# A change to a kernel

A Trainium2 kernel in raw Bass. Each change is traced through the code before it is run; then its result is given, and at the end why.

## The inputs

From the reference program:

~~~python
kernel_name = 'mk_recurrent_d4_jaxref_r8_f5cb34'
~~~

The reference program's inputs, by name, type and shape:

~~~text
L0_attn_X: float32 [2, 1024, 128]
L0_attn_Wq: float32 [2048, 128]
L0_attn_Wk: float32 [2048, 128]
L0_attn_Wv: float32 [2048, 128]
L0_attn_Wo: float32 [128, 2048]
L0_attn_lambda_q1: float32 [8, 128]
L0_attn_lambda_k1: float32 [8, 128]
L0_attn_lambda_q2: float32 [8, 128]
L0_attn_lambda_k2: float32 [8, 128]
L0_attn_rms_scale: float32 [256]
L0_ffn_w1_w: float32 [512, 128]
L0_ffn_w1_s: float32 [512]
L0_ffn_w2_w: float32 [512, 128]
L0_ffn_w2_s: float32 [512]
L0_ffn_h1_w: float32 [512, 512]
L0_ffn_h1_s: float32 [512]
L0_ffn_h2_w: float32 [512, 512]
L0_ffn_h2_s: float32 [512]
L0_ffn_w3_w: float32 [128, 512]
L0_ffn_w3_s: float32 [128]
L1_attn_W_qkv: float32 [384, 128]
L1_attn_W_o: float32 [128, 128]
L1_ffn_gate_w: float32 [8, 128]
L1_ffn_expert_w1: float32 [8, 128, 256]
L1_ffn_expert_w2: float32 [8, 256, 128]
L1_ffn_ln_gamma: float32 [128]
L1_ffn_ln_beta: float32 [128]
L2_attn_attn_circuit_params: float32 [16, 8]
L2_attn_ffn_circuit_params: float32 [16]
L2_attn_w1: float32 [512, 16]
L2_attn_b1: float32 [512]
L2_attn_w2: float32 [128, 512]
L2_attn_b2: float32 [128]
L2_attn_gamma1: float32 [128]
L2_attn_beta1: float32 [128]
L2_attn_gamma2: float32 [128]
L2_attn_beta2: float32 [128]
L2_ffn_gate_w: float32 [16, 128]
L2_ffn_Wg: float32 [16, 512, 128]
L2_ffn_Wu: float32 [16, 512, 128]
L2_ffn_Wd: float32 [16, 128, 512]
L2_ffn_Sg: float32 [256, 128]
L2_ffn_Su: float32 [256, 128]
L2_ffn_Sd: float32 [128, 256]
L3_attn_W1: float32 [128, 384]
L3_attn_b1: float32 [384]
L3_attn_W2: float32 [128, 128]
L3_attn_b2: float32 [128]
L3_ffn_kernel: float32 [128, 128]
L3_ffn_bias: float32 [128]
L3_ffn_a: float32 [128, 16]
L3_ffn_b: float32 [16, 128]
~~~

## The kernel

This version passes the check below. Parts that the changes do not touch are left out, as marked.

~~~python
import math
from contextlib import ExitStack
import numpy as np
import concourse.bass as bass
from concourse import mybir
F32 = mybir.dt.float32
F32R = mybir.dt.float32r
BF16 = mybir.dt.bfloat16
U32 = mybir.dt.uint32
I32 = mybir.dt.int32
ALU = mybir.AluOpType
ACT = mybir.ActivationFunctionType
AX = mybir.AxisListType
ADD, SUB, MUL, MAX, MIN = ALU.add, ALU.subtract, ALU.mult, ALU.max, ALU.min
T = 2048
# ... lines 16 to 23 left out
class Prog:
# ... lines 25 to 31 left out
    def op(self, e, fn, *after):
        t = Tok(e)
        self.q[e].append((fn, self._flat(after) + self.floor[e], t, False))
        self.floor[e] = []
        self.last[e] = t
        for d in self.q[e][-1][1]:
            d.used = True
        return t
# ... lines 40 to 62 left out
    def emit(self, nc, ctx):
        sems = {e: ctx.enter_context(nc.semaphore("s_" + e)) for e in self.ENGINES}
# ... lines 65 to 72 left out
        for e, d in self.dmas.items():
            for n, t in enumerate(d):
# ... lines 75 to 100 left out
        self.free = []
class Ring:
    def __init__(self, aps):
        self.slots = [Slot(a) for a in aps]
        self.n = 0
    def next(self):
        s = self.slots[self.n % len(self.slots)]
        self.n += 1
        return s
# ... lines 110 to 139 left out
def build(nc, A, out, dbg=None):
    P = Prog()
    ctx = ExitStack()
    with ctx:
        uses = {}
        def sb(name, shape, dt=F32, where=None):
            uses[name] = uses.get(name, 0) + 1
            if uses[name] > 1:
                name = f"{name}_{uses[name]}"
            return (where or ctx).enter_context(nc.sbuf_tensor(name, shape, dt))
        PS = ctx.enter_context(nc.psum_tensor("PS", [128, 8, 512], F32))
        def bank(b, n=1):
            return PS[:, b:b + n, :].rearrange("p b c -> p (b c)")
# ... lines 153 to 155 left out
        t_c = P.dma("sp", lambda e: e.dma_start(C[:, :], A["consts"][:, 0:ncol]))
        X = sb("X", [128, NT, 128])
        t_x = P.dma("sp", lambda e: e.dma_start(X[:, :, :], A["L0_attn_X"].rearrange("b (n p) d -> p (b n) d", p=128)))
        def cst(k, rows=slice(0, 128)):
# ... lines 160 to 167 left out
        XNT = sb("XNT", [128, T])
# ... lines 169 to 171 left out
        def dve(fn, *after):
            return P.op("dve", fn, *after)
# ... lines 174 to 179 left out
        def copy(e, o, i, *after):
            if e == "act":
                return P.op("act", lambda g: g.activation(o, i, ACT.Copy), *after)
            return P.op(e, lambda g: g.tensor_copy(o, i), *after)
        def tt(e, o, a, b, op, *after):
            return P.op(e, lambda g: g.tensor_tensor(o, a, b, op), *after)
        def ts(e, o, a, s1, s2, op0, op1, *after):
            if s2 is None:
                return P.op(e, lambda g: g.tensor_scalar(o, a, s1, None, op0), *after)
            return P.op(e, lambda g: g.tensor_scalar(o, a, s1, s2, op0, op1), *after)
# ... lines 190 to 194 left out
        def mm(o, l, r, start, stop, *after, skip=False):
            return P.op("pe", lambda g: g.matmul(o, l, r, start=start, stop=stop, skip_group_check=skip), *after)
# ... lines 197 to 203 left out
        def mm3(o, l, r, start, stop, *after):
            mm(o, l[0], r[0], start, False, *after)
            mm(o, l[0], r[1], False, False)
            return mm(o, l[1], r[0], False, stop)
# ... lines 208 to 210 left out
        def stats(src, mean, var, *after):
# ... lines 212 to 217 left out
            a2 = ts("dve", mean, mean, 0.5, None, MUL, None, a)
            b2 = tt("dve", d, d, d, MUL, b)
            b3 = ts("dve", d, d, 0.25, None, MUL, None, b2)
            return stt(var, var, 1.0 / 128, d, MUL, ADD, c, b3, a2)
        def norm(src, dst, *after):
# ... lines 223 to 225 left out
            return [ts("dve", dst[:, i, :], src[:, i, :], mean[:, i:i + 1], r[:, i:i + 1], SUB, MUL, b)
                    for i in range(NT)]
        def to_T(src, toks, banks, sink):
            ring = Ring([bank(b) for b in banks])
# ... lines 230 to 234 left out
        def layer0():
            with ExitStack() as L:
                H, S2 = 8, 1.0 / math.sqrt(128)
                LI = 0.8 - 0.6 * math.exp(-0.3)
                xh, xl = sb("xh", [128, T], F32R, L), sb("xl", [128, T], F32R, L)
                lam_q = XNT[:, :].rearrange("p (i n) -> p i n", i=2)
# ... lines 241 to 244 left out
                tl = [P.dma("sp", lambda e, i=i, n=n: e.dma_start(
                    lam[i], A[n].rearrange("(o h) d -> o (h d)", o=1).to_broadcast([128, 1024])))
                    for i, n in enumerate(("L0_attn_lambda_q1", "L0_attn_lambda_k1", "L0_attn_lambda_q2", "L0_attn_lambda_k2"))]
                tn = norm(X, XN, t_x)
                xt = []
                def sink(c, ps, t):
                    cs = slice(512 * c, 512 * c + 512)
                    r = split(ps, xh[:, cs], xl[:, cs], t)
# ... lines 253 to 260 left out
                t_lam = ts("dve", nlam, nlam, -LI, None, ADD, None, d)
                ST = sb("ST", [128, T], F32, L)
# ... lines 263 to 268 left out
        def attn0(K, H, S2, LI, xh, xl, xt, nlam, t_lam, ST):
# ... lines 270 to 276 left out
            E = [XNT[:, :].rearrange("p (j c) -> p j c", j=2), G[:, :, :].rearrange("p (j n) d -> p j (n d)", j=2)]
# ... lines 278 to 285 left out
            S = [Slot(bank(0, 2)), Slot(bank(2, 2))]
            TB = Ring([bank(4), bank(5)])
            OB = Slot(bank(6)[:, 0:256])
            PJ = Slot(bank(7))
# ... lines 290 to 293 left out
            t_r = P.dma("sp", lambda e: e.dma_start(rms[:, :], A["L0_attn_rms_scale"].rearrange("(c p) -> p c", p=128),
                                                    allow_slow_non_contiguous=True))
            rms_t = ts("dve", rms[:, :], rms[:, :], 1.0 - LI, None, MUL, None, t_r)
            units = [(b, h) for b in range(2) for h in range(H)]
            loads, wo_loads, wdone, wodone = {}, {}, {}, {}
            def load_w(u):
                h = units[u][1]
                loads[u] = [P.dma("sp", lambda e, n=n, i=i: e.dma_start(wraw[:, u % 2, i, :], A[n][:, h * 256:h * 256 + 256]),
                                  wdone.get(u - 2)) for i, n in enumerate(("WqT", "WkT", "WvT"))]
            def load_wo(u):
                h = units[u][1]
                wo_loads[u] = P.dma("sp", lambda e: e.dma_start(
                    woraw[:, u % 2, :, :], A["WoT"][h * 256:h * 256 + 256, :].rearrange("(c p) d -> p c d", p=128)), wodone.get(u - 2))
# ... lines 307 to 313 left out
            PB.slots = [PJ, TB.slots[0], TB.slots[1]]
# ... lines 315 to 323 left out
            def out_weights(u):
                wr = woraw[:, u % 2, :, :]
                c = [ts("pool", woraw[:, u % 2, c, :], woraw[:, u % 2, c, :], rms[:, c:c + 1], None, MUL, None, wo_loads[u], rms_t)
# ... lines 327 to 333 left out
            def project(u, wi, half, ck):
# ... lines 335 to 337 left out
                cs = slice(x0 + 512 * ck, x0 + 512 * ck + 512)
                ws = slice(128 * half, 128 * half + 128)
                t = mm3(s.ap, (wh[:, wi, ws], wl[:, wi, ws]), (xh[:, cs], xl[:, cs]), True, True, w_t[u], xt, s.free)
                o = slice(512 * ck, 512 * ck + 512)
# ... lines 342 to 350 left out
            def values(u, k2):
                x0 = 1024 * units[u][0]
                s = take()
                for kt in (2 * k2, 2 * k2 + 1):
                    cs = slice(x0 + 128 * kt, x0 + 128 * kt + 128)
                    t = mm3(s.ap[:, 256 * (kt % 2):256 * (kt % 2) + 256], (xh[:, cs], xl[:, cs]), (wh[:, 2, :], wl[:, 2, :]), True, True,
# ... lines 357 to 370 left out
            def scores(g, half, beside):
# ... lines 372 to 382 left out
                m = dve(lambda e: e.tensor_reduce(nm[:, half, i:i + 1], s.ap, AX.X, MAX, negate=True), t)
# ... lines 384 to 404 left out
            def turn(g, g4):
# ... lines 406 to 411 left out
                cs = slice(512 * g4, 512 * g4 + 512)
                hi, lo = dth[:, g % 2, cs], dtl[:, g % 2, cs]
# ... lines 414 to 419 left out
            def av(g, hf):
                u, i = divmod(g, 8)
                for kt in range(4 * hf, 4 * hf + 4):
                    cs = slice(128 * kt, 128 * kt + 128)
                    t = mm3(OB.ap, (dth[:, g % 2, cs], dtl[:, g % 2, cs]), (vh[:, kt, :], vl[:, kt, :]),
# ... lines 425 to 437 left out
            def factors(u):
                s1, a_, b_ = ss[:, u % 2, 0, :], sc[:, 3, :], sc[:, 4, :]
                a = tt("pool", a_, s1, s1, MUL, f_t[8 * u + 7])
                a = ts("pool", a_, a_, 1e-5, None, MUL, None, a)
                b = ts("pool", b_, sc[:, 9 + u % 2, :], 1.0 / 256, None, MUL, None, f_t[8 * u + 7])
# ... lines 443 to 448 left out
            def turn_out(u, i2):
# ... lines 450 to 458 left out
                at = slice(256 * (i2 % 2), 256 * (i2 % 2) + 256)
# ... lines 460 to 464 left out
            def out_proj(u, ck):
                b, h = units[u]
                cs = slice(0, 512)
                take()
                ot = [ot_t[u, 2 * ck], ot_t[u, 2 * ck + 1]]
                mm3(PJ.ap, (woh[:, 0, :], wol[:, 0, :]), (oth[:, 0, cs], otl[:, 0, cs]), True, False, wo_t[u], ot, PJ.free)
                t = mm3(PJ.ap, (woh[:, 1, :], wol[:, 1, :]), (oth[:, 1, cs], otl[:, 1, cs]), False, True)
# ... lines 472 to 545 left out
        def ffn0(K, xh, xl, ST):
# ... lines 547 to 553 left out
            def col(name, n):
                v = sb("c" + name, [128, n], F32, K)
                return v, P.dma("sp", lambda e: e.dma_start(v[:, :], A[name].rearrange("(c p) -> p c", p=128),
                                                            allow_slow_non_contiguous=True))
            (w1h, w1l), t1 = wload("w1", [128, 512], A["w1T"])
            (w2h, w2l), t2 = wload("w2", [128, 512], A["w2T"])
            (g1h, g1l), t3 = wload("g1", [128, 4, 512], A["h1T"].rearrange("(c p) n -> p c n", p=128))
            (g2h, g2l), t4 = wload("g2", [128, 4, 512], A["h2T"].rearrange("(c p) n -> p c n", p=128))
            (w3h, w3l), t5 = wload("w3", [128, 4, 128], A["w3T"].rearrange("(c p) n -> p c n", p=128))
# ... lines 563 to 570 left out
            R = Ring([bank(i) for i in range(8)])
# ... lines 572 to 574 left out
            for c in range(4):
                cs = slice(512 * c, 512 * c + 512)
# ... lines 577 to 584 left out
                for m in range(4):
                    ms = slice(128 * m, 128 * m + 128)
                    pa, pb_ = R.next(), R.next()
                    a = mm3(pa.ap, (w1h[:, ms], w1l[:, ms]), (xh[:, cs], xl[:, cs]), True, True, t1, pa.free)
                    bb = mm3(pb_.ap, (w2h[:, ms], w2l[:, ms]), (xh[:, cs], xl[:, cs]), True, True, t2, pb_.free)
                    tm = tmp.next()
                    s_ = fn(tm.ap, pa.ap, ACT.Silu, s1[:, m:m + 1], 0.0, a, d1, tm.free)
                    pa.free = [s_]
                    v = stt(tm.ap, pb_.ap, s2[:, m:m + 1], tm.ap, MUL, MUL, bb, s_, d2)
                    pb_.free = [v]
                    put(0, m, v, tm)
                for j, (gh, gl), sv, dd, tw in ((0, (g1h, g1l), s3, d3, t3), (1, (g2h, g2l), s4, d4, t4)):
                    hh, hl = hb[b][j]
                    for m in range(4):
                        ms = slice(128 * m, 128 * m + 128)
                        pa = R.next()
# ... lines 601 to 604 left out
                        s_ = fn(tm.ap, pa.ap, ACT.Gelu, sv[:, m:m + 1], 0.0, a, dd, tm.free)
                        pa.free = [s_]
                        put(j + 1, m, s_, tm)
                    hfree[b][j] = a
                hh, hl = hb[b][2]
                pa = R.next()
# ... lines 611 to 615 left out
                s_ = fn(g_.ap, pa.ap, ACT.Silu, s5[:, 0:1], 0.0, a, d5, g_.free)
                pa.free = [s_]
                p_ = tt("dve", ST[:, cs], ST[:, cs], g_.ap, MUL, s_)
                g_.free = [p_]
                pb_ = R.next()
# ... lines 621 to 626 left out
        def load(tile, src, *after, slow=False):
            return P.dma("sp", lambda e: e.dma_start(tile, src, allow_slow_non_contiguous=slow), *after)
        def bcast_rows(K, name, n):
            v = sb("b_" + name, [128, n], F32, K)
            return v[:, :], load(v[:, :], A[name].rearrange("(o n) -> o n", o=1).to_broadcast([128, n]))
        def prep(K, xh, xl):
            tn = norm(X, XN, t_x)
            xt, xf = [], []
            def sink(c, ps, t):
                cs = slice(512 * c, 512 * c + 512)
                w = copy("act", XNT[:, cs], ps, t)
                a = copy("act", xh[:, cs], ps, t)
                b = tt("dve", xl[:, cs], XNT[:, cs], f(xh[:, cs]), SUB, a, w)
                xt.extend([a, b])
                xf.append(w)
                return [w, a]
            to_T(XN, tn, (0, 1, 2, 3), sink)
            return xt, xf, tn
# ... lines 645 to 650 left out
        def wsplit2(K, name, shape, src, eng="pool"):
            raw = sb("r_" + name, shape, F32, K)
            hi, lo = sb("h_" + name, shape, F32R, K), sb("l_" + name, shape, F32R, K)
            d = load(raw[:], src)
# ... lines 655 to 657 left out
        def ffn1(xh, xl, xt, xf):
            with ExitStack() as K:
                gw = sb("gw", [128, 8], F32, K)
                t_g = load(gw[:, :], A["gate1T"])
                selb = sb("selb", [8, 1024], BF16, K)
                self_ = sb("self", [8, 1024], F32, K)
                t_s = copy("dve", selb[:, :], self_[:, :], load(self_[:, :], A["consts"][0:8, off["sel8"][0]:off["sel8"][1]]))
                lg, pr, oh, cd = [sb(n, [128, NT, 8], F32, K) for n in ("lg", "pr", "oh", "cd")]
                v = sb("v16", [128, 6, NT], F32, K)
                ohT = sb("ohT", [8, T], BF16, K)
# ... lines 668 to 671 left out
                xmh, xml = sb("xmh", [128, 2, T], F32R, K), sb("xml", [128, 2, T], F32R, K)
                tmp = Ring([sb(f"t1_{i}", [128, 512], F32, K)[:, :] for i in range(4)])
                hh = Ring([(sb(f"hh_{i}", [128, 512], F32R, K), sb(f"hl_{i}", [128, 512], F32R, K)) for i in range(4)])
                YS = sb("YS", [128, T], F32, K)
                YT = sb("YT", [128, NT, 128], F32, K)
                ps = bank(4)[:, 0:128].rearrange("p (n e) -> p n e", e=8)
                for i in range(NT):
                    t = mm(ps[:, i, :], XNT[:, 128 * i:128 * i + 128], gw[:, :], True, True, xf, t_g)
                a = dve(lambda g: g.tensor_reduce(v[:, 0, :], ps, AX.X, MAX), t)
# ... lines 681 to 685 left out
                a = dve(lambda g: g.tensor_reduce(v[:, 2, :], pr[:], AX.X, MAX), a)
                b = ts("dve", v[:, 3, :], v[:, 2, :], 1e-8, None, ADD, None, a)
# ... lines 688 to 692 left out
                a = dve(lambda g: g.tensor_reduce(v[:, 5, :], cd[:], AX.X, MAX), a)
                a = tt("dve", oh[:], cd[:], bc(v[:, 5, :], [128, NT, 8]), ALU.is_equal, a)
                tb = Ring([bank(5), bank(6)])
# ... lines 696 to 702 left out
                BC = Ring([bank(6), bank(7)])
                HP = Ring([bank(4), bank(5)])
                BC.slots[0].free = BC.slots[1].free = HP.slots[0].free = HP.slots[1].free = t_oh
# ... lines 706 to 708 left out
                def wload(e):
                    i = e % 2
                    d = [load(w1r[:, i, :], A["L1_ffn_expert_w1"][e], wfree[i]),
                         load(w2r[:, i, :, :], A["L1_ffn_expert_w2"][e].rearrange("(c p) d -> p c d", p=128), wfree[i])]
# ... lines 713 to 718 left out
                for e in range(8):
# ... lines 720 to 722 left out
                    for c in range(4):
                        cs = slice(512 * c, 512 * c + 512)
                        s = BC.next()
                        t = mm(s.ap, selb[:, 128 * e:128 * e + 128], ohT[:, cs], True, True, t_s, t_oh, s.free)
                        r1 = tt("dve", xmh[:, i, cs], f(xh[:, cs]), s.ap, MUL, t, xt, mfree[i])
                        r2 = tt("dve", xml[:, i, cs], f(xl[:, cs]), s.ap, MUL, t)
                        s.free = [r1, r2]
                        xm_t.append([r1, r2])
                    for c in range(4):
                        cs = slice(512 * c, 512 * c + 512)
                        for m in range(2):
                            s = HP.next()
                            ms = slice(128 * m, 128 * m + 128)
                            t = mm3(s.ap, (w1h[:, i, ms], w1l[:, i, ms]), (xmh[:, i, cs], xml[:, i, cs]), True, True, wts[e], xm_t[c], s.free)
# ... lines 737 to 750 left out
                t_y = [copy("act", YS[:, 512 * c:512 * c + 512], bank(c), last) for c in range(4)]
                tb = Ring([bank(4), bank(5), bank(6), bank(7)])
                r_all = []
                for c in range(4):
                    s = tb.next()
                    for j in range(4):
                        n = 4 * c + j
                        t = tr(s.ap[:, 128 * j:128 * j + 128], YS[:, 128 * n:128 * n + 128], t_y, mfree, BC.slots[0].free, BC.slots[1].free)
# ... lines 759 to 763 left out
        def down1(p, w2h, w2l, wts, wfree):
            e, c, m, hb, tk = p
            i = e % 2
            t = mm3(bank(c), (w2h[:, i, m, :], w2l[:, i, m, :]), (hb.ap[0][:, :], hb.ap[1][:, :]),
# ... lines 768 to 772 left out
        def attn_weights(K, E, kind):
# ... lines 774 to 781 left out
            R, WV, zr, b1r = early[:, 0:384], early[:, 384:512], early[:, 512:1024], early[:, 1024:1408]
            t_w = load(R, A["WqkvT"] if kind == 1 else A["L3_attn_W1"])
            t_wo = load(WO[:, :], A["W1oT"] if kind == 1 else A["L3_attn_W2"])
            if kind == 1:
                part = lambda w: R[:, 128 * w:128 * w + 128].rearrange("p (h d) -> p h d", h=16)
            else:
                part = lambda w: R[:, :].rearrange("p (h t d) -> p t h d", h=16, t=3)[:, w]
            t_z = pool(lambda g: g.memset(zr[:, :], 0.0))
            t_w4 = []
            t_wv = copy("pool", WV[:, :].rearrange("p (h d) -> p h d", h=16), part(2), t_w)
            for w in range(2):
# ... lines 793 to 796 left out
                t_w4 += [copy("pool", W4h[:, w, :, 3, :], z8, t_z), copy("pool", W4l[:, w, :, 3, :], z8, t_z)]
            m3 = cst("m3")
            a = [copy("pool", bq[:, 0, :], zr[:, 0:4], t_z),
                 copy("pool", bq[:, 1, :], m3[:, 2:3].to_broadcast([128, 4]))]
            t_b1 = b2r = t_b2 = None
            if kind == 3:
                t_b1 = load(b1r, A["L3_attn_b1"].rearrange("(o n) -> o n", o=1).to_broadcast([128, 384]))
                b2r, t_b2 = b2[:, :], load(b2[:, :], A["L3_attn_b2"].rearrange("(o n) -> o n", o=1).to_broadcast([128, 128]))
                b1v = A["L3_attn_b1"].rearrange("(q h t d) -> t h d q", q=4, h=4, t=3)
                a = [load(bq[32 * hh + 8 * g3:32 * hh + 8 * g3 + 8, w, :], b1v[w, hh], a, slow=True)
                     for w in range(2) for g3 in range(3) for hh in range(4)]
            t_b = [ts("pool", bm[:, w, :], bq[:, w, :], m3[:, w:w + 1], None, MUL, None, a) for w in range(2)]
            t_id = copy("pool", identb[:, :], ident)
            if kind == 1:
                t_mk = copy("pool", mk[:, :], cst("band"))
            else:
                t_mk = [copy("pool", mk[:, 0:128], cst("caus")), copy("pool", mk[:, 128:256], cst("causT"))]
            va = VA[:, 0:NT * 144].rearrange("p (n h c) -> p n h c", n=NT, c=9)
            t_1 = [pool(lambda g: g.memset(va[:, :, :, 8:9], 1.0)), pool(lambda g: g.memset(VA[:, NT * 144:], 0.0))]
            def values(xf):
                t_v = []
                for c in range(4):
                    B = bank(4 + c)
                    for j in range(4):
                        n = 4 * c + j
                        t = mm(B[:, 128 * j:128 * j + 128], XNT[:, 128 * n:128 * n + 128], WV[:, :], True, True, xf, t_wv)
                    o = va[:, 4 * c:4 * c + 4, :, 0:8]
                    i4 = B.rearrange("p (n h d) -> p n h d", n=4, h=16)
                    for j in range(4):
                        if kind == 3:
                            bv = b1r.rearrange("p (h t d) -> p t h d", t=3, d=8)[:, 2]
                            t_v.append(tt("dve", o[:, j], i4[:, j], bv, ADD, t, t_b1))
                        else:
                            t_v.append(copy("dve", o[:, j], i4[:, j], t))
                P.floor["pe"].extend(t_v)
            return (W4h, W4l, t_w4, WO, t_wo, b2r, t_b2, bq, bm, t_b, identb, t_id, mk, t_mk, VA, t_1), values
        def attn_small(kind, xh, xl, xt, xf, weights):
            W4h, W4l, t_w4, WO, t_wo, b2r, t_b2, bq, bm, t_b, identb, t_id, mk, t_mk, VA, t_1 = weights
            with ExitStack() as K:
                m3 = cst("m3")
                AO = XN
                W = 1024 if kind == 3 else 256
# ... lines 839 to 850 stand in the diff
                P2 = sb("P2", [128, 2, 4, 4], F32, K)
                AVS = Ring([sb(f"AVS{i}", [128, 512], F32, K)[:, :] for i in range(2)])
                SB = [Slot(bank(i)) for i in range(5)]
                RS, CS = Ring([]), Ring([])
                AVB = [Slot(bank(5)), Slot(bank(6))]
                MI = Slot(bank(7))
# ... lines 857 to 863 stand in the diff
                quads = [(b, q) for b in range(2) for q in range(4)]
                NH = 4 * len(quads)
                k_t, q_t, mt, ex_t, ets = {}, {}, {}, {}, {}
                def project(n, w, ck, MI=MI):
                    b, q = quads[n]
                    cs = slice(1024 * b + 512 * ck, 1024 * b + 512 * ck + 512)
                    o = slice(512 * ck, 512 * ck + 512)
                    wf = lambda x: x[:, w, 4 * q:4 * q + 4, :, :].rearrange("p h g c -> p (h g c)")
                    t = mm3(MI.ap, (wf(W4h), wf(W4l)), (xh[:, cs], xl[:, cs]), True, True, t_w4, xt, MI.free)
                    h_ = hm.next()
                    e1 = fn(h_.ap, MI.ap, ACT.Identity, m3[:, w:w + 1], bm[:, w, q:q + 1], t, t_b, h_.free)
                    MI.free = [e1]
                    if w:
                        ks = KS[n % 3]
                        e2 = stt(ks.ap[:, o], MI.ap, bq[:, w, q:q + 1], f(h_.ap), ADD, SUB, e1, ks.free)
                        MI.free.append(e2)
                        k_t.setdefault(n, []).append(e2)
                    else:
                        for hh in range(4):
                            s = QH[n % 3][hh]
                            r = slice(32 * hh, 32 * hh + 32)
                            e2 = stt(s.ap[r, o], MI.ap[r, :], bq[r, w, q:q + 1], f(h_.ap)[r, :], ADD, SUB, e1, s.free)
                            MI.free.append(e2)
                            q_t.setdefault((n, hh), []).append(e2)
                    h_.free = [e2]
                def rows(x):
                    n, hh = divmod(x, 4)
                    s, ks, M = QH[n % 3][hh], KS[n % 3], MM[n % 2]
                    col = slice(32 * hh + 24, 32 * hh + 25)
                    steps = []
                    after = [q_t[n, hh], k_t[n]]
                    def reduce(o, i, t):
                        return dve(lambda g: g.tensor_reduce(o, i, AX.X, MAX, negate=True), t, t_mm, mm_free[n % 2])
                    if kind == 3:
# ... lines 898 to 904 left out
                        for i, c0, c1, first in parts:
                            def step(i=i, c0=c0, c1=c1, first=first):
                                b_ = RS.next()
                                wd = max(c1 - c0, 256)
                                t = mm(b_.ap[:, 0:wd], s.ap[:, 128 * i:128 * i + 128], ks.ap[:, c0:c0 + wd], True, first, after, b_.free)
                                if not first:
                                    t = mm(b_.ap[:, c1 - c0 - 128:c1 - c0], identb[:, :], mk[:, 0:128], False, True, t_id, t_mk)
# ... lines 912 to 919 left out
                    else:
                        for i2 in range(4):
                            def step(i2=i2):
                                b_ = RS.next()
                                for i in (2 * i2, 2 * i2 + 1):
                                    r = rng(i)
                                    o = b_.ap[:, 256 * (i % 2):256 * (i % 2) + 256]
                                    mm(o, s.ap[:, 128 * i:128 * i + 128], ks.ap[:, r:r + 256], True, False, after, b_.free)
                                    u = r - 128 * i + 128
                                    t = mm(o, identb[:, :], mk[:, u:u + 256], False, True, t_id, t_mk)
# ... lines 930 to 934 left out
                def maxima(n, c):
# ... lines 936 to 938 left out
                    for hh in range(4):
                        r = slice(32 * hh, 32 * hh + 32)
                        o = QH[n % 3][hh].ap[r, 512 * c:512 * c + 512]
# ... lines 942 to 947 left out
                def cols(x):
                    n, hh = divmod(x, 4)
                    s, ks = QH[n % 3][hh], KS[n % 3]
                    et = ets[x] = ET.next()
# ... lines 952 to 954 left out
                    if kind == 3:
# ... lines 956 to 963 left out
                        for j, q0, q1 in parts:
                            def step(j=j, q0=q0, q1=q1):
# ... lines 966 to 969 left out
                                t = mm(c.ap[:, 0:wd], ks.ap[:, 128 * j:128 * j + 128], s.ap[:, q1 - wd:q1], True, not diag, after, c.free)
                                if diag:
                                    t = mm(c.ap[:, b0:b0 + 128], identb[:, :], mk[:, 128:256], False, True)
# ... lines 973 to 977 left out
                    else:
                        for j2 in range(4):
                            def step(j2=j2):
                                c = CS.next()
                                for j in (2 * j2, 2 * j2 + 1):
                                    r = rng(j)
                                    o = c.ap[:, 256 * (j % 2):256 * (j % 2) + 256]
                                    mm(o, ks.ap[:, 128 * j:128 * j + 128], s.ap[:, r:r + 256], True, False, after, c.free)
                                    u = r - 128 * j + 128
                                    t = mm(o, identb[:, :], mk[:, u:u + 256], False, True)
# ... lines 988 to 996 left out
                def avs(x):
# ... lines 998 to 1019 left out
                    for k_ in range(max(len(p_) for p_ in per)):
                        def step(k_=k_):
                            for g in range(4):
# ... lines 1023 to 1026 left out
                                r = slice(32 * g, 32 * g + 32)
                                t = P.op("pe", lambda e, j=j, e0=e0, e1=e1, c0=c0, c1=c1, first=first, last_=last_, v0=v0, r=r, g=g: e.matmul(
                                    bk.ap[r, c0:c1], VA[:, v0:v0 + 32], et.ap[:, j, e0:e1], start=first, stop=last_,
                                                                  skip_group_check=True, tile_position=(0, 32 * g)), ex_t[x], t_v, t_1, bk.free)
                            et.free = [t]
                            av_t[x] = t
                        steps.append(step)
                    if hh % 2:
                        def take_out():
                            s = AVS.next()
                            a = copy("act", s.ap, bk.ap, av_t[x], s.free)
                            bk.free = [a]
                            out_q.append((x, s, a))
                        steps.append(take_out)
                    return steps
                out_q = []
                ao = []
                def give_out():
                    x, s, a = out_q.pop(0)
                    n, hh = divmod(x, 4)
                    b, q = quads[n]
                    for j in range(4):
                        t = tr(MI.ap[:, 128 * j:128 * j + 128], s.ap[:, 128 * j:128 * j + 128], a, MI.free if j == 0 else None)
                    s.free = [t]
                    v4 = MI.ap.rearrange("p (h i c) -> p h i c", h=2, c=32)
                    r = dve(lambda g: g.reciprocal(rc[:, :, :], v4[:, :, :, 8:9].rearrange("p h i c -> p h (i c)")), t)
                    MI.free = []
                    for k_ in range(2):
                        h = 4 * q + hh - 1 + k_
                        MI.free.append(tt("dve", AO[:, 8 * b:8 * b + 8, 8 * h:8 * h + 8], v4[:, k_, :, 0:8], bc(rc[:, k_, :], [128, 8, 8]), MUL, r))
# ... lines 1057 to 1062 stand in the diff
                        RS.slots = SB[:]
                    elif x == 5:
                        RS.slots, CS.slots, RS.n, CS.n = SB[0:3], SB[3:5], 0, 0
                    elif x == NH:
                        CS.slots, CS.n = SB[:], 0
                    misc = []
                    if hh == 0 and 1 <= n <= len(quads):
                        misc += [lambda c=c: maxima(n - 1, c) for c in range(2)]
                    if n + 1 < len(quads) and hh in (1, 2):
                        misc += [lambda w=w: project(n + 1, w, hh - 1) for w in (1, 0)]
                    if out_q:
                        misc.append(give_out)
                    ra = rows(x) if x < NH else []
                    ca = cols(x - 5) if 0 <= x - 5 < NH else []
                    va_ = avs(x - 6) if 0 <= x - 6 < NH else []
                    for k_ in range(14):
                        if k_ < len(ra):
                            ra[k_]()
                        if k_ < len(va_):
                            va_[k_]()
                        if k_ < len(ca):
                            ca[k_]()
                        if k_ % 3 == 1 and misc:
                            misc.pop(0)()
                    if hh == 3 and x < NH:
                        rows_end[n] = mt[n][-1]
                while out_q:
                    give_out()
                aT = Ring([s.ap for s in AVS.slots])
                for a_, s_ in zip(aT.slots, AVS.slots):
                    a_.free = s_.free
                rg = Ring([bank(0), bank(1), bank(2), bank(3)])
                xd = []
                for s in rg.slots:
                    s.free = [b_.free for b_ in SB]
                where = {8 * b + tile_of(half, g): 8 * b + 4 * half + g for b in range(2) for half in range(2) for g in range(4)}
                for c in range(4):
                    s = rg.next()
                    for j in range(4):
                        t = tr(s.ap[:, 128 * j:128 * j + 128], AO[:, where[4 * c + j], :], ao, s.free if j == 0 else None)
                    at = aT.next()
                    a = copy("act", at.ap, s.ap, t, at.free)
                    s.free = [a]
                    s = rg.next()
                    for j in range(4):
                        t = mm(s.ap[:, 128 * j:128 * j + 128], at.ap[:, 128 * j:128 * j + 128], WO[:, :], True, True, a, t_wo, s.free if j == 0 else None)
                    at.free = [t]
                    o = scratch[:, 512 * (c % 2):512 * (c % 2) + 512].rearrange("p (j d) -> p j d", j=4)
                    sv = s.ap.rearrange("p (j d) -> p j d", j=4)
                    g_ = G[:, 4 * c:4 * c + 4, :]
                    if kind == 3:
                        a = tt("dve", o, sv, bc(b2r, [128, 128, 4]).rearrange("p d j -> p j d"), ADD, t, t_b2, xd[-2:-1])
                        s.free = [a]
                        a = tt("dve", o, o, g_, MUL, a)
                    else:
                        a = tt("dve", o, sv, g_, MUL, t, xd[-2:-1])
                        s.free = [a]
                    xd.append(tt("dve", X[:, 4 * c:4 * c + 4, :], X[:, 4 * c:4 * c + 4, :], o, ADD, a))
            P.barrier()
        def layer1():
            with ExitStack() as K:
                xh, xl = sb("xh", [128, T], F32R, K), sb("xl", [128, T], F32R, K)
                with ExitStack() as E:
                    weights, values = attn_weights(K, E, 1)
                    xt, xf, _ = prep(K, xh, xl)
                    values(xf)
                    ffn1(xh, xl, xt, xf)
                attn_small(1, xh, xl, xt, xf, weights)
# ... lines 1131 to 1139 stand in the diff
                B = bank(0)
                a = dve(lambda g: g.tensor_reduce(s8[:, 0:1], kw[:, :], AX.X, MAX, apply_absolute_value=True), t1)
                a = tr(B[0:1, 0:128], s8[:, 0:1], a)
                a = dve(lambda g: g.tensor_reduce(row[0:1, 0:1], B[0:1, 0:128], AX.X, MAX), a)
                a = mm(B[:, 128:129], cst("ones")[0:1, :], row[0:1, 0:1], True, True, a)
                a = ts("dve", s8[:, 1:2], B[:, 128:129], 1.0 / 7.0, None, MUL, None, a)
# ... lines 1146 to 1165 stand in the diff
                    fn(g_, g_, ACT.Silu, 1.0, 0.0, a)
            P.barrier()
        def layer3():
            with ExitStack() as K:
                xh, xl = sb("xh", [128, T], F32R, K), sb("xl", [128, T], F32R, K)
                with ExitStack() as E:
                    weights, values = attn_weights(K, E, 3)
                    xt, xf, _ = prep(K, xh, xl)
                    values(xf)
                    ffn3(xf)
                attn_small(3, xh, xl, xt, xf, weights)
        def cosine(v, k, n, half_pi, *after):
            c1 = float(np.float32(6.28125))
            c2 = float(np.float32(2 * math.pi - 6.28125))
            a = ts("dve", k, v, 1.0 / (2 * math.pi), 0.25, MUL, ADD, *after)
            a = ts("dve", k, k, RND, -RND, ADD, ADD, a)
            b = stt(v, k, -c1, v, MUL, ADD, a)
            b = stt(v, k, -c2, v, MUL, ADD, b)
            b = ts("dve", v, v, float(np.float32(1.570795)), float(np.float32(-4.712388)), MIN, MAX, b)
            return fn(v, v, ACT.Sin, 1.0, half_pi, b)
        def attn2(K, S):
            with ExitStack() as L:
                hp = sb("hp", [128, 1], F32, L)
                t_hp = dve(lambda g: g.memset(hp[:, :], float(np.float32(math.pi / 2))))
                gb = [bcast_rows(L, "L2_attn_" + n, 128) for n in ("gamma1", "beta1", "gamma2", "beta2")]
                w1 = sb("l2w1", [16, 512], F32, L)
                w2 = sb("l2w2", [128, 4, 128], F32, L)
                b1, b2 = sb("l2b1", [128, 4], F32, L), sb("l2b2", [128, 1], F32, L)
                tw = [load(w1[:, :], A["l2w1T"]), load(w2[:, :, :], A["l2w2T"].rearrange("(c p) n -> p c n", p=128)),
                      load(b1[:, :], A["L2_attn_b1"].rearrange("(c p) -> p c", p=128), slow=True),
                      load(b2[:, :], A["L2_attn_b2"].rearrange("(c p) -> p c", p=128), slow=True)]
                X1 = sb("X1", [128, NT, 128], F32, L)
                k = sb("kk", [128, T], F32, L)
                c = S[:, :, :].rearrange("p n d -> p (n d)")
                a = copy("pool", S[:, :, :], XN[:, :, :])
                a = cosine(c, k[:, :], T, hp[:, :], a, t_hp)
# ... lines 1202 to 1211 left out
                qT = sb("qT", [16, T], F32, L)
                R = Ring([bank(i) for i in range(8)])
# ... lines 1214 to 1217 left out
                for cc in range(4):
                    s = R.next()
# ... lines 1220 to 1224 left out
                    for m in range(4):
                        s = R.next()
                        t = mm(s.ap, w1[:, 128 * m:128 * m + 128], qT[:, 512 * cc:512 * cc + 512], True, True, z, tw, s.free)
# ... lines 1228 to 1230 left out
                    s = R.next()
                    for m in range(4):
                        t = mm(s.ap, w2[:, m, :], hT[0][:, m, :], m == 0, m == 3, hts, s.free if m == 0 else None)
# ... lines 1234 to 1237 left out
                    s = R.next()
# ... lines 1239 to 1247 left out
        def ranks(psum, m_b, beforeb, onesb, *after):
            mm(psum.rearrange("p t e -> p (t e)"), beforeb, m_b.rearrange("p t e -> p (t e)"), True, True, *after)
            for t0 in range(NT - 1):
                n = NT - 1 - t0
                src = bc(m_b[:, t0, :], [128, 16, n]).rearrange("p e n -> p n e")
                t = mm(psum[:, t0 + 1:, :], onesb, src, False, True, skip=True)
            return t
        def ffn2(K0, S, xf, tn):
            E = 16
            xd = nc.dram_tensor("xn_rows", [T, 128], F32, kind="Internal").ap()
            yd = nc.dram_tensor("y_rows", [T, 128], F32, kind="Internal").ap()
            t_xd = P.dma("sp", lambda e: e.dma_start(xd.rearrange("(n p) d -> p n d", p=128), XN[:, :, :]), tn)
            with ExitStack() as K:
# ... lines 1261 to 1264 left out
                t_g = load(gw[:, :], A["gate2T"])
                SC = sb("SC", [128, NT, 16], F32, K)
                v = sb("v2", [128, 2, NT], F32, K)
                B = bank(0)
                ps = B[:, 0:256].rearrange("p (n e) -> p n e", e=16)
                for i in range(NT):
                    t = mm(ps[:, i, :], XNT[:, 128 * i:128 * i + 128], gw[:, :], True, True, xf, t_g)
                a = dve(lambda g: g.tensor_reduce(v[:, 0, :], ps, AX.X, MAX), t)
# ... lines 1273 to 1279 left out
                for j in range(2):
                    t = tr(B[:, 256 + 128 * j:384 + 128 * j], scf[:, j, :], t_sc)
                s2f = S2[:, :, :].rearrange("p j t -> p (j t)")
                a = copy("dve", s2f, B[:, 256:512], t)
# ... lines 1284 to 1286 left out
                B1 = bank(1)
                b = dve(lambda g: g.memset(cur[:, :], 0))
                rd = None
                for bit in range(29, -1, -1):
                    b = ts("dve", cand[:, :], cur[:, :], 1 << bit, None, ALU.bitwise_or, None, b)
                    c_ = dve(lambda g: g.tensor_scalar(junk[:, :], s2f, f(cand[:, :]), 0.0, ALU.is_ge, ADD, accum_out=cnt[:, 0:1]), b, a)
                    t = mm(B1[:, 0:1], cst("same_e"), cnt[:, 0:1], True, True, c_)
                    d = ts("dve", dl[:, :], B1[:, 0:1], 256.0, float(1 << bit), ALU.is_ge, MUL, t)
# ... lines 1295 to 1299 left out
                g2 = ts("dve", eq, s2f, thr, None, ALU.is_equal, None, b)
                t = mm(B1[:, 0:1], cst("same_e"), cnt[:, 0:1], True, True, g1)
                need = ts("dve", cnt[:, 1:2], B1[:, 0:1], -1.0, 256.0, MUL, ADD, t)
# ... lines 1303 to 1306 left out
                def back(src, *after):
                    for j in range(2):
                        t = tr(B[:, 128 * j:128 * j + 128], src[:, j, :], *after)
                    return t
                t = back(EQ, g2)
                m1 = copy("dve", mb[:, :, :].rearrange("p t e -> p (t e)"), B[:, 0:256], t)
                r3 = bank(2)[:, 0:256].rearrange("p (t e) -> p t e", e=16)
# ... lines 1314 to 1316 left out
                for j in range(2):
                    t = tr(B[:, 256 + 128 * j:384 + 128 * j], rkf[:, j, :], a)
                rk2 = RK2[:, :, :].rearrange("p j t -> p (j t)")
                a = ts("dve", rk2, B[:, 256:512], cnt[:, 1:2], None, ALU.is_lt, None, t, need)
# ... lines 1321 to 1324 left out
                sv = B[:, 0:256].rearrange("p (t e) -> p t e", e=16)
# ... lines 1326 to 1329 left out
                t_rk = ts("dve", RK[:], RK[:], 999.0, None, ADD, None, a)
# ... lines 1331 to 1342 left out
                SP_ = Ring([bank(2), bank(3)])
                SP_.slots[0].free = [t_rk]
# ... lines 1345 to 1351 left out
                GU = Ring([bank(4), bank(5), bank(6)])
                TBk = Slot(bank(7))
                OUTB = Slot(bank(0))
# ... lines 1355 to 1357 left out
                def wload(e):
                    i = e % 3
                    wt[e] = [load(wg[:, i, :], A["WgT"][e], wfree[i]), load(wu[:, i, :], A["WuT"][e], wfree[i]),
                             load(wd[:, i, :].rearrange("p (c d) -> p c d", c=4), A["WdT"][e].rearrange("(c p) d -> p c d", p=128), wfree[i])]
                def pick(e):
                    oh = OH.next()
                    o_t = []
                    for t0 in range(NT):
                        o_t.append(ts("dve", oh.ap[:, t0, :], iob[:, :], RK[:, t0, e:e + 1], None, ALU.is_equal, None, t_rk, t_io, oh.free))
                    s = SP_.next()
                    for hf in range(2):
                        for t0 in range(NT):
                            t = mm(s.ap[:, 5 * hf:5 * hf + 5], oh.ap[:, t0, 128 * hf:128 * hf + 128], R5[:, t0, e, :], t0 == 0, t0 == NT - 1,
# ... lines 1371 to 1385 left out
                def expert(e, xg, gts, w_t):
# ... lines 1387 to 1395 left out
                    for m in range(4):
                        s = GU.next()
                        ms = slice(128 * m, 128 * m + 128)
                        mm(s.ap[:, 0:256], wg[:, i, ms], xt_.ap, True, True, a, wt[e], s.free)
                        t = mm(s.ap[:, 256:512], wu[:, i, ms], xt_.ap, True, True)
# ... lines 1401 to 1405 left out
                    for hf in range(2):
                        for m in range(4):
                            t = mm(OUTB.ap[:, 128 * hf:128 * hf + 128], ht.ap[:, m, 128 * hf:128 * hf + 128], wd[:, i, 128 * m:128 * m + 128],
# ... lines 1409 to 1432 left out
                tw = [load(sg[:, :], A["SgT"]), load(su[:, :], A["SuT"]), load(sd[:, :, :], A["SdT"].rearrange("(c p) d -> p c d", p=128))]
                R = Ring([bank(i) for i in range(8)])
                hb = Ring([sb(f"shb{i}", [128, 2, 512], F32, K) for i in range(2)])
                for c in range(4):
                    cs = slice(512 * c, 512 * c + 512)
                    h_ = hb.next()
                    h_t = []
                    for m in range(2):
                        ms = slice(128 * m, 128 * m + 128)
                        s1, s2 = R.next(), R.next()
                        t1 = mm(s1.ap, sg[:, ms], XNT[:, cs], True, True, tw, s1.free)
                        t2 = mm(s2.ap, su[:, ms], XNT[:, cs], True, True, s2.free)
                        g_ = fn(h_.ap[:, m, :], s1.ap, ACT.Gelu, 1.0, 0.0, t1, h_.free)
                        u = tt("dve", h_.ap[:, m, :], s2.ap, h_.ap[:, m, :], MUL, g_, t2)
                        s1.free, s2.free = [g_], [u]
                        h_t.append(u)
                    s = R.next()
                    for j in range(4):
                        for m in range(2):
                            t = mm(s.ap[:, 128 * j:128 * j + 128], h_.ap[:, m, 128 * j:128 * j + 128], sd[:, m, :], m == 0, m == 1,
# ... lines 1453 to 1458 left out
                    a = tt("dve", g_, g_, S[:, 4 * c:4 * c + 4, :], MUL, a)
                    tt("dve", X[:, 4 * c:4 * c + 4, :], X[:, 4 * c:4 * c + 4, :], g_, ADD, a)
            P.barrier()
        def layer2():
            with ExitStack() as K:
                S = sb("S2br", [128, NT, 128], F32, K)
                with ExitStack() as K2:
                    xh, xl = sb("xh", [128, T], F32R, K2), sb("xl", [128, T], F32R, K2)
                    _, xf, tn = prep(K2, xh, xl)
                P.barrier()
                attn2(K, S)
                ffn2(K, S, xf, tn)
        for n, L in enumerate((layer0, layer1, layer2, layer3)):
            if n not in LAYERS:
                continue
            L()
            if dbg is not None and n in dbg:
                td = P.dma("sp", lambda e, n=n: e.dma_start(dbg[n].rearrange("(n p) d -> p n d", p=128), X[:, :, :]))
                for q in P.floor.values():
                    q.append(td)
        end = P.dma("sp", lambda e: e.dma_start(out.rearrange("b (n p) d -> p (b n) d", p=128), X[:, :, :]))
        P.op("sp", lambda e: e.nop(), end, list(P.dmas.values()))
        P.emit(nc, ctx)
_NAMES = ["L0_attn_X", "L0_attn_lambda_q1", "L0_attn_lambda_k1", "L0_attn_lambda_q2", "L0_attn_lambda_k2",
          "L0_attn_rms_scale", "L0_ffn_w1_s", "L0_ffn_w2_s", "L0_ffn_h1_s", "L0_ffn_h2_s", "L0_ffn_w3_s",
          "L1_ffn_expert_w1", "L1_ffn_expert_w2", "L1_ffn_ln_gamma", "L1_ffn_ln_beta",
          "L2_attn_b1", "L2_attn_b2", "L2_attn_gamma1", "L2_attn_beta1", "L2_attn_gamma2", "L2_attn_beta2",
          "L3_attn_W1", "L3_attn_b1", "L3_attn_W2", "L3_attn_b2", "L3_ffn_kernel", "L3_ffn_bias", "L3_ffn_a", "L3_ffn_b"]
# ... lines 1487 to 1493 stand in the diff
    for n, s in _TURNED.items():
        arrays[n] = np.ascontiguousarray(np.swapaxes(np.asarray(inputs[s]), -1, -2))
    arrays["consts"] = make_consts()[1]
    return arrays
def kernel(**inputs):
    import concourse.bacc as _bacc
    from concourse.bass_utils import run_bass_kernel_spmd as _run
    nc = _bacc.Bacc("TRN2", target_bir_lowering=False, num_devices=1)
    arrays = layout(inputs)
    args = {n: nc.dram_tensor("in_" + n, a.shape, mybir.dt.from_np(a.dtype), kind="ExternalInput").ap()
            for n, a in arrays.items()}
    out = nc.dram_tensor("out_x", (2, 1024, 128), F32, kind="ExternalOutput").ap()
    build(nc, args, out)
    r = _run(nc, [{"in_" + n: a for n, a in arrays.items()}], core_ids=[0])
    return r.results[0]["out_x"]
~~~

## The check

Each version is built for the chip and then run in the instruction-level simulator with its race detector on. The run must end, and the outputs must be finite and agree with the reference within bounds. A version can fail by a data race, a semaphore race, a deadlock, NaN or inf, wrong values, a read of memory that it has not written, or a refusal by the build. The simulator fills memory that was never written with NaN and refuses most reads of bytes that still belong to an earlier tile.

## Change 1, to the kernel above

~~~diff
--- before.py
+++ after.py
@@ -839,12 +839,13 @@
                 ET = Ring([sb(f"ET{i}", [128, 8, W], F32, K) for i in range(2)])
                 scratch = ET.slots[1].ap[:, :, :].rearrange("p j w -> p (j w)")[:, 0:1024]
                 QH = [[Slot(sb(f"QH{i}", [128, 1024], F32R, K)) for i in range(4)] for _ in range(3)]
-                t_z = [P.op(e, lambda g, cs=cs: g.memset(XNT[:, cs], 0.0))
-                       for e, cs in (("dve", slice(0, 1024)), ("pool", slice(1024, T)))]
-                for n, s_ in enumerate(QH):
-                    for s in s_:
-                        s.free = [copy(e, s.ap[:, 512 * c:512 * c + 512], XNT[:, 0:512], t_z[0])
-                                  for c, e in enumerate(("act", "dve") if n == 0 else ("pool", "pool"))]
+                t_z = dve(lambda g: g.memset(scratch[:, 0:512], 0.0))
+                def clear(n, engines):
+                    for s in QH[n]:
+                        s.free = [copy(e, s.ap[:, 512 * c:512 * c + 512], scratch[:, 0:512], t_z) for c, e in enumerate(engines)]
+                        ET.slots[1].free += s.free
+                clear(0, ("act", "dve"))
+                clear(2, ("pool", "pool"))
                 KS = [Slot(sb(f"KS{i}", [128, 1024], F32R, K)) for i in range(3)]
                 hm = Ring([sb(f"hm{i}", [128, 512], F32R, K)[:, :] for i in range(2)])
                 rc = sb("rc", [128, 2, 8], F32, K)
@@ -857,7 +858,7 @@
                 scale = 1.0 / math.sqrt(8)
                 t_v = None
                 MM = [XNT[:, 1024 * i:1024 * i + 1024].rearrange("p (i c) -> p i c", i=8) for i in range(2)]
-                t_mm = [t_z, [s.free for s_ in QH for s in s_]]
+                t_mm = [dve(lambda g: g.memset(XNT[:, :], 0.0))]
                 mm_free = [None, None]
                 def rng(i):
                     return min(max(128 * i - 64, 0), 768)
@@ -1057,6 +1058,7 @@
                     ao.extend(MI.free)
                 for i, (w, ck) in enumerate(((1, 0), (0, 0), (1, 1), (0, 1))):
                     project(0, w, ck, SB[i])
+                clear(1, ("act", "act"))
                 for x in range(NH + 8):
                     n, hh = divmod(x, 4)
                     if x == 0:
@@ -1131,9 +1133,9 @@
         def ffn3(xf):
             with ExitStack() as K:
                 kw = sb("kw", [128, 128], F32, K)
-                la = sb("la", [128, 16], F32, K)
                 lb = sb("lb", [16, 128], F32, K)
-                t1, t2, t3 = load(kw[:, :], A["L3_ffn_kernel"]), load(la[:, :], A["L3_ffn_a"]), load(lb[:, :], A["L3_ffn_b"])
+                la = sb("la", [16, 128], F32, K)
+                t1, t2, t3 = load(kw[:, :], A["L3_ffn_kernel"]), load(la[:, :], A["aT"]), load(lb[:, :], A["L3_ffn_b"])
                 bias, tb = bcast_rows(K, "L3_ffn_bias", 128)
                 s8 = sb("s8", [128, 8], F32, K)
                 row = sb("row", [1, 128], F32, K)
@@ -1146,20 +1148,15 @@
                 b = dve(lambda g: g.reciprocal(s8[:, 2:3], s8[:, 1:2]), a)
                 b = ts("dve", kw[:, :], kw[:, :], s8[:, 2:3], RND, MUL, ADD, b)
                 b = ts("dve", kw[:, :], kw[:, :], -RND, 7.0, ADD, MIN, b)
-                t_k = ts("dve", kw[:, :], kw[:, :], -8.0, s8[:, 1:2], MAX, MUL, b)
-                zT = sb("zT", [16, T], F32, K)
+                b = ts("dve", kw[:, :], kw[:, :], -8.0, s8[:, 1:2], MAX, MUL, b)
+                a = mm(B[:, 256:384], la[:, :], lb[:, :], True, True, t2, t3)
+                t_k = tt("dve", kw[:, :], kw[:, :], B[:, 256:384], ADD, a, b)
                 R = Ring([bank(i) for i in range(1, 5)])
                 for c in range(4):
                     s = R.next()
-                    t = mm(s.ap[0:16, :], la[:, :], XNT[:, 512 * c:512 * c + 512], True, True, t2, xf, s.free)
-                    z = copy("act", zT[:, 512 * c:512 * c + 512], s.ap[0:16, :], t)
-                    s.free = [z]
-                    s = R.next()
                     for j in range(4):
                         n = 4 * c + j
-                        o = s.ap[:, 128 * j:128 * j + 128]
-                        mm(o, XNT[:, 128 * n:128 * n + 128], kw[:, :], True, False, t_k, s.free if j == 0 else None)
-                        t = mm(o, zT[:, 128 * n:128 * n + 128], lb[:, :], False, True, z, t3)
+                        t = mm(s.ap[:, 128 * j:128 * j + 128], XNT[:, 128 * n:128 * n + 128], kw[:, :], True, True, t_k, xf, s.free if j == 0 else None)
                     g_ = G[:, 4 * c:4 * c + 4, :]
                     a = tt("dve", g_, s.ap.rearrange("p (j d) -> p j d", j=4), bc(bias, [128, 128, 4]).rearrange("p d j -> p j d"), ADD, t, tb)
                     s.free = [a]
@@ -1487,7 +1484,7 @@
 _TURNED = {"WqT": "L0_attn_Wq", "WkT": "L0_attn_Wk", "WvT": "L0_attn_Wv", "WoT": "L0_attn_Wo",
            "w1T": "L0_ffn_w1_w", "w2T": "L0_ffn_w2_w", "h1T": "L0_ffn_h1_w", "h2T": "L0_ffn_h2_w", "w3T": "L0_ffn_w3_w",
            "WqkvT": "L1_attn_W_qkv", "W1oT": "L1_attn_W_o", "gate1T": "L1_ffn_gate_w",
-           "l2w1T": "L2_attn_w1", "l2w2T": "L2_attn_w2", "gate2T": "L2_ffn_gate_w",
+           "aT": "L3_ffn_a", "l2w1T": "L2_attn_w1", "l2w2T": "L2_attn_w2", "gate2T": "L2_ffn_gate_w",
            "WgT": "L2_ffn_Wg", "WuT": "L2_ffn_Wu", "WdT": "L2_ffn_Wd", "SgT": "L2_ffn_Sg", "SuT": "L2_ffn_Su", "SdT": "L2_ffn_Sd"}
 def layout(inputs):
     arrays = {n: np.ascontiguousarray(inputs[n]) for n in _NAMES}
~~~

### Trace

1. The hunks.
- Hunk 1: the zero source moves from `XNT` to `scratch[:, 0:512]`, written by one VectorE memset `t_z`. `clear` copies it into `QH[0]` (act, dve) and `QH[2]` (pool, pool), and adds the copy tokens to `ET.slots[1].free`.
- Hunk 2: `t_mm` becomes one VectorE memset of all `XNT`, with no `after`.
- Hunk 3: `clear(1, ("act", "act"))` follows the four `project(0, ...)` calls.
- Hunk 4: `la` becomes [16, 128], loaded from `A["aT"]`.
- Hunk 5: a new matmul into `B[:, 256:384]` (bank 0), a VectorE add into `kw`, `zT` removed, one matmul per output block.
- Hunk 6: `"aT": "L3_ffn_a"` in `_TURNED`.

2. The bytes of `scratch`. `scratch` is the flat view of `ET.slots[1]`, columns 0:1024. For kind 1, W = 256 gives 8 × 256 = 2048 columns per slot; for kind 3, 8192. Columns 0:512 lie inside in both. The memset writes exactly the columns that the copies read, and each copy waits on `t_z`. The tile is newly allocated in `K` over bytes that earlier phases used. Is the memset ordered behind them? `ffn3` ends in `P.barrier()`, and `op` adds `self.floor[e]` to the first op of each engine, so the VectorE memset takes the floor there. The end of `ffn1` and the body of `barrier` are left out. The copies are SBUF to SBUF, fp32 into F32R, so GpSimd touches no PSUM.

3. When is `ET.slots[1]` overwritten? `cols` takes `et = ets[x] = ET.next()`: `cols(0)` gets slot 0 at loop x = 5, `cols(1)` gets slot 1 at loop x = 6. All three `clear` calls run before the loop, so `ET.slots[1].free` then holds 3 × 4 × 2 = 24 copy tokens. `Slot` starts with `self.free = []`, and `+=` extends that list only, leaving each `s.free` as it is. The line that writes `et.ap` is left out; `et.free = [t]` in `avs` shows that this list is the slot's release. `avs(1)` replaces it at loop x = 7, after `cols(1)` has been recorded at x = 6. The tail writes `scratch` through `tt(..., t, ...)`, where `t` follows `ao`, which follows the whole attention chain. The change hands the zero readers to the slot's release list before its first reuse.

4. Does moving `clear(1)` leave a `QH` slot read unzeroed or zeroed late? `project(0, w, ck)` uses `QH[0 % 3]`, cleared beforehand, and its `stt` waits on `s.free`. `QH[1]` is first written at loop x = 1 (n = 0, hh = 1) by `project(1, 0, 0)`, then x = 2 by `project(1, 0, 1)`. Both are recorded after `clear(1)`, and `e2 = stt(s.ap[r, o], ..., e1, s.free)` waits on both copies of that slot. `QH[2]` first comes at x = 5. The readers in `rows` wait on `q_t[n, hh]`, which carry the copies transitively, so all 128 partitions of `s.ap` are written before any matmul reads them. `maxima(n - 1, c)` first runs at x = 4 on `QH[0]`; on `QH[1]` it runs at x = 8, behind `rows` of quad 1. Its waits are left out, and its inputs come from `MM`, written by reduces that follow `q_t`.

5. The waits that leave `t_mm`. Before, `t_mm` held every `QH` copy because those copies read `XNT[:, 0:512]`, which `MM[0]` overwrites in `reduce`. The copies now read `scratch`, so that hazard is gone with the wait. `reduce` still lists `t_mm`, so each `tensor_reduce` into `MM` waits for the new memset, which covers columns 0:2048, both `MM[0]` and `MM[1]`.

6. Can the `XNT` memset overtake earlier readers of `XNT` (`values`, `ffn1`, `ffn3`, all on TensorE, and `prep` on VectorE)? It has no `after`. The floor was taken by `t_z`, the first VectorE op, and `op` then resets `self.floor[e] = []`. Between the two VectorE ops stand the four VectorE copies of `clear(0)`, each waiting on `t_z` itself. The Trainium skill, "PSUM — Partial Sum Buffer", states that the VectorE queue is strict FIFO. The memset therefore starts after `t_z` completed, which started after the floor waits were met. Columns 1024:2048, earlier cleared by GpSimd under its own floor, now fall under the VectorE floor the same way. GpSimd's first op is now a copy that takes its own floor.

7. Deadlock? `clear(1)` on ScalarE waits only on `t_z`, already done. `clear(0)` and `clear(2)` likewise. Every token named is recorded before its waiter, so the new edges all point backward in program order.

8. The arithmetic of `ffn3`. Old form: `zT = la.T @ XNT` with `la` = a [128, 16], then `o = X @ kw + zT.T @ lb` = X·kw + (X·a)·b. New form: `layout` swaps the last two axes, so `aT` is [16, 128], matching the tile and contiguous. `mm(B[:, 256:384], la, lb)` gives `la.T @ lb` = a·b, shape [128, 128], contraction over 16 partitions starting at 0 for both operands. `kw += a·b` comes after the clamp and rescale `b`, so X·(kw + a·b) equals the old sum up to fp32 rounding order. All tiles are F32.

9. Bank 0 in `ffn3`. Printed accesses: `tr(B[0:1, 0:128])` on TensorE, the VectorE reduce of it, `mm(B[:, 128:129])`, the VectorE read `ts(s8[:, 1:2], B[:, 128:129], ...)`. The new matmul waits only on the loads `t2, t3`. On the TensorE queue it follows `mm(B[:, 128:129], ...)`, which waits on the reduce; the Trainium skill, "TensorE: Matmul & The Clock Gate", states that matmuls start and end in program order. So the new matmul is behind the reduce.

10. Is it ordered against `ts("dve", s8[:, 1:2], B[:, 128:129], ...)`? That read waits on `mm(B[:, 128:129])` only. The new matmul does not wait on that token or on `b`, and with `t2`, `t3` landed it issues right behind the same matmul. Neither waits for the other. The addresses are disjoint: column 128 against columns 256:384. The bank is the same, and both span all four quadrants. The Trainium skill, "PSUM — Partial Sum Buffer", states that a TensorE write and a VectorE read in one bank and quadrant collide even on disjoint columns. Step 9 covered only the reduce; this pair is unordered, a PSUM bank conflict.

11. The rest of hunk 5. `start=True` clears only written-bits, so column 128 keeps its data. `t_k` waits on `a` and `b` and has one PSUM input. The loop takes banks 1, 2, 3, 4 for c = 0 to 3, each once, waiting on `t_k` and `xf`; each block is a closed group on its own 128 columns. SBUF use shrinks by `zT`.

12. Weighing. The `attn_small` hunks close on printed waits, with the `et` writer unseen. The values of `ffn3` agree. One fault stands: `mm(B[:, 256:384], ...)` writes bank 0 with nothing ordering it against the VectorE read of `B[:, 128:129]`. The missing edge exists on every schedule. It goes unreported only if the detector compares bytes rather than banks. The forecast is a data race in layer 3.

Verdict before the run: it fails with a data race (chance of passing: 42 in 100).

### Result

The version failed with a data race.

~~~text
PsumBankConflict: PSUM bank conflict (core 0): DVE READ(PS) and the earlier PE WRITE(PS) both use PSUM bank 0, partitions 0-31, and nothing orders them: the earlier instruction is PE instruction #10938 and engine DVE is only synchronized with PE instructions through #10937.
Prior Instruction I-13260 :  PE Matmult wait:S[s_dma_sp4]>=144 out=[dt.float32@PS_set+256:[[4096, 128], [1, 128]]] in=[dt.float32@lb_set:[[128, 16], [1, 128]], dt.float32@la_set:[[128, 16], [1, 128]]] start_tensor_calc=True stop_tensor_calc=True tile_size=(32, 128) tile_position=(0, 0)  update:S[s_pe]++1
Current Instruction I-25818 : DVE TensorScalarPtr wait:S[s_pe]>=1820 out=[dt.float32@s8_set+1:[[8, 128], [1, 1]]] in=[dt.float32@PS_set+128:[[4096, 128], [1, 1]], 0.14285714285714285] op0=AluOpType.mult reverse0=False op1=AluOpType.bypass reverse1=False apply_transpose=False is_tensor_scalar_addr=False is_scalar_tensor_tensor=False is_tensor_tensor_scan=False negate_second_output=False  update:S[s_dve]++1
~~~

## Trying a fix

Step 10 found this fault. PE instruction #10938 is the new matmul into `PS` from column 256; the DVE read of `PS` column 128 is the `ts` by 1/7, synchronized with PE only through #10937, the matmul into `B[:, 128:129]`. The new matmul must wait on that `ts`.

~~~diff
--- before.py
+++ after.py
@@ -1150,5 +1150,5 @@
                 b = ts("dve", kw[:, :], kw[:, :], -RND, 7.0, ADD, MIN, b)
                 b = ts("dve", kw[:, :], kw[:, :], -8.0, s8[:, 1:2], MAX, MUL, b)
-                a = mm(B[:, 256:384], la[:, :], lb[:, :], True, True, t2, t3)
+                a = mm(B[:, 256:384], la[:, :], lb[:, :], True, True, t2, t3, b)
                 t_k = tt("dve", kw[:, :], kw[:, :], B[:, 256:384], ADD, a, b)
                 R = Ring([bank(i) for i in range(1, 5)])
~~~

`b` is then the last VectorE step on `kw`, which follows the reciprocal and so the read of column 128 through printed waits. The matmul cannot start before that read has ended, and `t_k` already waits on the matmul, so no cycle arises. Bank 0 has no other printed user in `ffn3`. A remaining risk is a second fault in the later `attn_small` hunks, where the writer of `et.ap` and the body of `maxima` are left out. Chance of passing: 86 in 100.

The patched version passed the check.

The run confirms that `b` closes the race; the version was not run on a chip. The patch cures it with more order than needed: `a`, still the token of that `ts`, suffices. With `b` the matmul also waits for the reciprocal and the three `ts` on `kw`, none of which touches PSUM. The wait on `a` was not run. "must wait" is too strong: recording the matmul ahead of the `tr` would also do. "no other printed user" is false: `tr`, the reduce and `t_k` use bank 0.

## Why change 1 failed

The rule comes from the page cited in step 10: two engines must be ordered per bank and quadrant, even on disjoint columns. In the kernel before the change every bank 0 access in `ffn3` waited on the one before it through `a`, and later matmuls went to banks 1 to 4.

A chip would be harmed when the two accesses overlap in time: that page reports status 1004 and mostly wrong data for a colliding reader, less for a small footprint such as this one column, which holds the largest magnitude in `kw`, from which the scale is computed (not run).

The trace in hindsight. Step 10 decided it. Step 11 is false in "SBUF use shrinks by `zT`": `zT` frees 8192 bytes per partition, `la` grows from 64 to 512, so the net is 7744. The result settles the doubt of step 12: between two engines in PSUM, the detector compares banks and quadrants, not bytes. Step 7 is inexact in "likewise": the first ScalarE copy of `clear(0)` and the first GpSimd copy of `clear(2)` also take their engine's floor, besides `t_z`. Steps 2 and 6 rested on the left-out body of `barrier` and on the left-out end of `ffn1`, step 3 on the unseen writer of `et.ap`, step 4 on the waits of `maxima`. The patched version keeps those hunks, so the simulator accepts them together. The trace named no second fault, and the run showed none.

To carry over. When a change adds an access to a PSUM bank already in use in raw Bass, list every access by another engine to that bank and the same quadrants, and find the order, by a direct wait or through other instructions, between each and the new access. Disjoint columns do not separate them.
